# A change to a kernel

A Trainium2 kernel in raw Bass. Each change is traced through the code before it is run; then its result is given, and at the end why.

## The inputs

From the reference program:

~~~python
kernel_name = 'mk_gnn_preln_d1_gnn_r64_40eea1'
~~~

The reference program's inputs, by name, type and shape:

~~~text
x: float32 [100000, 128]
src: int32 [25000]
dst: int32 [25000]
edge_attr_64: float32 [25000, 64]
L0_gnn_msg_w1: float32 [192, 128]
L0_gnn_msg_b1: float32 [128]
L0_gnn_msg_w2: float32 [128, 128]
L0_gnn_msg_b2: float32 [128]
L0_gnn_upd_w1: float32 [256, 128]
L0_gnn_upd_b1: float32 [128]
L0_gnn_upd_w2: float32 [128, 128]
L0_gnn_upd_b2: float32 [128]
~~~

## The kernel

This version passes the check below. Parts that the changes do not touch are left out, as marked.

~~~python
import concourse.bass as bass
from concourse import mybir
from concourse.alu_op_type import AluOpType as ALU
from contextlib import ExitStack
def bass_preln_gnn(
    nc: bass.Bass,
    x: bass.AP,
    src: bass.AP,
    dst: bass.AP,
    edge_attr: bass.AP,
    msg_w1: bass.AP,
    msg_b1: bass.AP,
# ... lines 13 to 19 left out
):
    f32 = mybir.dt.float32
    bf16 = mybir.dt.bfloat16
    i32 = mybir.dt.int32
    ACT = mybir.ActivationFunctionType
    AX = mybir.AxisListType
    NODES, D = x.shape
    EDGES, DE = edge_attr.shape
    EPS = 1e-5
    P = 128
    T = 16
    GN = P * T
    C = 4
    GE = P * C
    Q = T // 4
    G = -(-NODES // GN)
    LAST = G - 1
    R = 4
    QV = 2
    TV = 9
    AHEAD = 2
    assert 2 * DE == P and C == 4 and T == 16 and 8 < TV < 12
    assert G == -(-EDGES // GE) and LAST % R == 0
    NODE_LAST = NODES - GN
    EDGE_LAST = EDGES - GE
    CARRY_LAST = EDGE_LAST - 1 - (LAST - 1) * GE
# ... lines 46 to 51 stand in the diff
    SW = EDGES // SB
    FLAT = 4 * SW + (4 + SB) * GE + 2
    assert SW * SB == EDGES
    ctx = ExitStack()
    with ctx:
        def sb(name, shape, dt=f32):
            return ctx.enter_context(nc.sbuf_tensor(name, shape, dt))
        def ps(name):
            return ctx.enter_context(nc.psum_tensor(name, [P, 512], f32))
        def sem(name):
            return ctx.enter_context(nc.semaphore(name))
        mask_dram = nc.dram_tensor("mask_dram", [G, GE], bf16, kind="Internal").ap()
        src_sorted = nc.dram_tensor("src_sorted", [EDGES, 1], i32, kind="Internal").ap()
        dst_sorted = nc.dram_tensor("dst_sorted", [EDGES, 1], i32, kind="Internal").ap()
        erow_dram = nc.dram_tensor("erow_dram", [G * GE, D], f32, kind="Internal").ap()
        attr_sorted = nc.dram_tensor("attr_sorted", [EDGES, DE], f32, kind="Internal").ap()
        W1a = sb("W1a", [D, D])
# ... lines 69 to 82 stand in the diff
        xin = [sb(f"xin{s}", [P, T, D]) for s in range(R)]
        y = [sb(f"y{s}", [P, T, D]) for s in range(2)]
        hT = [sb(f"hT{s}", [D, 512]) for s in range(2)]
        uT = [sb(f"uT{q}", [D, 4, P]) for q in range(Q)]
        xs = [sb(f"xs{s}", [P, C, D]) for s in range(R)]
        xd = [sb(f"xd{s}", [P, C, D]) for s in range(R)]
        ys = [sb(f"ys{s}", [P, C, D]) for s in range(2)]
        yd = [sb(f"yd{s}", [P, C, D]) for s in range(2)]
        ea = [sb(f"ea{s}", [P, C, DE]) for s in range(2)]
        mask = [sb(f"mask{s}", [P, GE], bf16) for s in range(2)]
        run = [sb(f"run{s}", [D, GE]) for s in range(2)]
        hsT, hdT, eaT = sb("hsT", [D, GE]), sb("hdT", [D, GE]), sb("eaT", [P, 2 * P])
        zT, ueT = sb("zT", [D, GE]), sb("ueT", [D, C, P])
# ... lines 96 to 103 left out
        DEXT = FLAT - GE - 2
        dext = flat[0:G, DEXT:DEXT + GE + 2].bitcast(i32)
        d_prev, d_cur, d_next = dext[:, 0:GE], dext[:, 1:GE + 1], dext[:, 2:GE + 2]
        srow = ueT[0:G, :, :].rearrange("g c p -> g (c p)").bitcast(i32)
        gidx = sb("gidx", [G, 1], i32)
# ... lines 109 to 120 stand in the diff
        skip = sb("skip", [P, 1])
        flags = sb("flags", [1, 2], i32)
        bT = [ps("bT0"), ps("bT1")]
# ... lines 124 to 129 stand in the diff
        s_store = [sem(f"s_store{s}") for s in range(R)]
        s_keep = [sem(f"s_keep{s}") for s in range(R)]
        s_scat = [sem(f"s_scat{s}") for s in range(R)]
        s_late, s_back = sem("s_late"), sem("s_back")
        s_w, s_dext, s_srow, s_mstore = sem("s_w"), sem("s_dext"), sem("s_srow"), sem("s_mstore")
        s_fill, s_ident, s_iota = sem("s_fill"), sem("s_ident"), sem("s_iota")
        s_idc, s_bad = sem("s_idc"), sem("s_bad")
        s_sorted_keys = sem("s_sorted_keys")
        s_flag_ps, s_flag = sem("s_flag_ps"), sem("s_flag")
        s_mrow, s_idf, s_idx_ps, s_idx = sem("s_mrow"), sem("s_idf"), sem("s_idx_ps"), sem("s_idx")
        s_w2t_ps, s_w2t, s_v_ps, s_v = sem("s_w2t_ps"), sem("s_w2t"), sem("s_v_ps"), sem("s_v")
        s_ln = sem("s_ln")
        s_root = sem("s_root")
        s_tiles_stats = sem("s_tiles_stats")
        s_y = sem("s_y")
        s_ye = sem("s_ye")
        s_y2, s_y3 = sem("s_y2"), sem("s_y3")
        v_c2 = sem("v_c2")
        s_c2 = sem("s_c2")
        p_hT, p_ea, p_hs, p_hd = sem("p_hT"), sem("p_ea"), sem("p_hs"), sem("p_hd")
        p_pre, p_z, p_m, p_out, p_oute = (sem(n) for n in ("p_pre", "p_z", "p_m", "p_out", "p_oute"))
# ... lines 151 to 156 stand in the diff
        dst_blk = flat[0:G, 0:SW].bitcast(i32)
        pos_blk = flat[0:G, SW:2 * SW]
        cmp_a, cmp_b = flat[0:G, 2 * SW:3 * SW], flat[0:G, 3 * SW:4 * SW]
        base_f = 4 * SW
        own = flat[0:G, base_f:base_f + GE]
        own_b = flat[0:G, base_f + GE:base_f + 2 * GE]
# ... lines 163 to 168 stand in the diff
        def filled(i, k, slots):
            return (R // slots) * i + k // slots + 1
        def node_rows(t, base):
            return t[bass.ds(base, GN), :].rearrange("(p t) d -> p t d", t=T)
        def attr_rows(t, base):
# ... lines 174 to 183 stand in the diff
        def _(sp):
# ... lines 185 to 201 stand in the diff
                for b in range(SB):
                    if b:
                        sp.wait_ge(r_step, 4 * GE * b)
                    sp.dma_start(dst_blk, dst[b * SW:(b + 1) * SW].partition_broadcast(G)).then_inc(r_blk, 16)
                sp.wait_ge(r_rank, 1)
                def attr_column(c):
                    rest = edge_attr[0:LAST * GE, :].rearrange("(g n) d -> g n d", n=GE)[:, c, :]
                    sp.dma_start(attr_row[0:LAST, :], rest).then_inc(r_row, 16)
                    sp.dma_start(attr_row[LAST:G, :], edge_attr[bass.ds(c + EDGE_LAST, 1), :]).then_inc(r_row, 16)
                attr_column(0)
                with sp.Fori(1, GE) as c:
                    sp.wait_ge(r_scat, c * 48)
                    attr_column(c)
# ... lines 215 to 227 stand in the diff
            def load_edges(g, base, s):
                m = mask_dram[bass.ds(g, 1), :].rearrange("a n -> (a n)")
                sp.dma_start(mask[s][:, :], m.partition_broadcast(P)).then_inc(s_ea[s], 16)
                with sp.If(unsorted != 0):
                    sp.dma_start(ea[s][:, :, :], attr_rows(attr_sorted, base)).then_inc(s_ea[s], 16)
                with sp.If(unsorted == 0):
# ... lines 234 to 236 left out
            def keep_rows(g, s):
                sp.wait_ge(v_oute, g + 1)
                sp.dma_start(erow_dram[bass.ds(g * GE, GE), :].rearrange("(p c) d -> p c d", c=C),
                             xd[s][:, :, :]).then_inc(s_keep[s], 16)
# ... lines 241 to 272 left out
            for k in range(R):
                sp.wait_ge(s_keep[k], 16 * (LAST // R))
                sp.wait_ge(s_store[k], 16 * (LAST // R + Q * (k == 0)))
        @block.gpsimd
        def _(pool):
            def carry_wait(n=0):
                pool.tensor_tensor(out=pad[:, n:n + 1], in0=ident[0:1, 0:1], in1=ident[0:1, 0:1], op=ALU.add)
# ... lines 280 to 291 stand in the diff
                pool.iota(pos_blk, pattern=[[1, SW]], base=0, channel_multiplier=0,
                          allow_small_or_imprecise_dtypes=True).then_inc(r_iota, 1)
                pool.iota(own, pattern=[[1, GE]], base=0, channel_multiplier=0,
                          allow_small_or_imprecise_dtypes=True).then_inc(r_iota, 1)
                pool.wait_ge(r_rank, 1)
                pool.wait_ge(s_srow, 32)
                with pool.Fori(0, GE) as c:
                    pool.wait_ge(r_row, (c + 1) * 32)
                    pool.tensor_copy(rank_col, rank[:, bass.ds(c, 1)]).then_inc(r_col, 1)
                    pool.tensor_copy(src_col, srow[:, bass.ds(c, 1)]).then_inc(r_col, 1)
                    pool.tensor_copy(dst_col, dext[:, bass.ds(c + 1, 1)]).then_inc(r_col, 1)
                    pool.wait_ge(r_col, 3 * (c + 1))
                    carry_wait()
                    off = bass.IndirectOffsetOnAxis(rank_col, 0)
                    pool.indirect_dma_start(attr_sorted, off, attr_row, None).then_inc(r_scat, 16)
                    pool.indirect_dma_start(src_sorted, off, src_col, None).then_inc(r_scat, 16)
# ... lines 308 to 313 stand in the diff
                                            bass.IndirectOffsetOnAxis(in_idx[:, g, n, c:c + 1], 0)).then_inc(s_src[g % R], 16)
            def scatter(g, table):
# ... lines 316 to 326 stand in the diff
                    if old >= 0:
                        pool.wait_ge(s_ye, 2 * old + 1)
                    gather(0, xs[n % R], n)
                    if old >= 0:
# ... lines 331 to 336 stand in the diff
                    scatter(g - 1, row_idx)
            pool.wait_ge(v_oute, G)
            pool.wait_ge(s_store[LAST % R], 16 * (LAST // R + Q))
# ... lines 340 to 352 stand in the diff
                    pool.wait_ge(s_back, 16 * (g + 1))
                    pool.wait_ge(s_oi, g + 1)
                    carry_wait()
                    for c in range(C):
                        pool.indirect_dma_start(out, bass.IndirectOffsetOnAxis(o_idx[:, c:c + 1], 0), xd[0][:, c, :], None,
# ... lines 358 to 371 stand in the diff
                        last.then_inc(s_y3, 1)
            def norm_edges(s, r, js):
                for j in js:
                    t, tile, k = (xs[r], ys, j) if j < C else (xd[r], yd, j - C)
                    last = nc.scalar.activation(tile[s][:, k, :], t[:, k, :], ACT.Identity,
# ... lines 377 to 389 stand in the diff
                nc.scalar.activation(st_root[:, j], st_v[:, j], ACT.Sqrt).then_inc(s_root, 1)
            root(0, slice(0, T))
            act.wait_ge(s_w2t_ps, 1)
# ... lines 393 to 405 stand in the diff
            def evac_u(g, k):
                act.wait_ge(p_pre, Q * g + k + 1)
                nc.scalar.activation(uT[k][:, :, :].rearrange("d c p -> d (c p)"), bP[0][:, :], ACT.Relu,
                                     bias=c1[:, 0:1]).then_inc(a_u, 1)
            def group(i, k):
                g, s = R * i + k, k % 2
                more = not isinstance(g, int) or g < LAST
                act.wait_ge(p_hT, Q * g + 2)
                relu_scaled(hT[1][:, :], bT[1][:, :]).then_inc(a_hT, 1)
                act.wait_ge(p_ea, g + 1)
                nc.scalar.activation(eaT[:, :], bM[:, 0:2 * P], ACT.Copy).then_inc(a_ea, 1)
# ... lines 417 to 437 left out
                nc.scalar.activation(ueT[:, :, :].rearrange("d c p -> d (c p)"), run[s][:, :], ACT.Relu,
                                     bias=c1[:, 0:1]).then_inc(a_ue, 1)
                if more:
                    act.wait_ge(s_ln, LN * (g + 3))
                    norm_edges(1 - s, (k + 1) % R, range(0, C))
                evac_u(g, 3)
                if more:
                    norm_edges(1 - s, (k + 1) % R, range(C, NE))
                    act.wait_ge(p_hT, Q * g + 5)
                    relu_scaled(hT[0][:, :], bT[0][:, :]).then_inc(a_hT, 1)
                    norm_tiles(1 - s, (k + 1) % R, range(TV, T - 4))
            for g in range(G):
# ... lines 450 to 538 stand in the diff
                V_.tensor_tensor(out=st_dif[:, j], in0=st[:, j, 1], in1=st[:, j, 4], op=ALU.subtract).then_inc(s_ln, 1)
                V_.scalar_tensor_tensor(out=st_q[:, j], in0=st[:, j, 2], scalar=float(D) * EPS, in1=st[:, j, 5],
                                        op0=ALU.add, op1=ALU.add).then_inc(s_ln, 1)
                V_.tensor_tensor(out=st_sum[:, j], in0=st[:, j, 1], in1=st[:, j, 4], op=ALU.add).then_inc(s_ln, 1)
                dve.wait_ge(s_ln, n + 1)
                V_.tensor_tensor(out=st_dd[:, j], in0=st_dif[:, j], in1=st_dif[:, j], op=ALU.mult).then_inc(s_ln, 1)
                dve.wait_ge(s_ln, n + 3)
                V_.tensor_scalar(mean[s][:, j], st_sum[:, j], 0.5, None, ALU.mult).then_inc(s_ln, 1)
                dve.wait_ge(s_ln, n + 4)
                V_.scalar_tensor_tensor(out=st_v[:, j], in0=st_dd[:, j], scalar=float(D) / 4, in1=st_q[:, j],
                                        op0=ALU.mult, op1=ALU.add).then_inc(s_ln, 1)
# ... lines 550 to 579 left out
            def norm(g, r, q, start=None):
                s = r % 2
                start = 4 * q if start is None else start
                for k in range(start, min(4 * q + 4, TV)):
                    last = norm_tile(s, r, k)
                last.then_inc(s_y, 1)
            dense_tiles = slice(0, T)
            dve.wait_ge(s_x[0], 16)
            stats(0, range(T)).then_inc(s_tiles_stats, 1)
            ln_variance(0, 0, dense_tiles)
            ln_inverse(0, dense_tiles)
            ln_newton1(0, dense_tiles)
# ... lines 592 to 600 stand in the diff
            ln_variance(1, 0, edge_tiles)
            ln_inverse(1, edge_tiles)
# ... lines 603 to 636 stand in the diff
                    dve.wait_ge(v_c2, g + 1)
                if q >= 2:
                    dve.wait_ge((s_y2, s_y3)[q - 2], g + 1)
                o = xin[r][:, 4 * q:4 * q + 4, :].rearrange("p t d -> p (t d)")
                V_.tensor_tensor(out=o, in0=bO[q % 2][:, :], in1=o, op=ALU.add).then_inc(v_out, 1)
            def group(i, k):
                g, s = R * i + k, k % 2
                more = not isinstance(g, int) or g < LAST
                if more:
                    nxt = (k + 1) % R
                    dve.wait_ge(s_x[nxt], 16 * filled(i, k + 1, R))
                    dve.wait_ge(s_ln, LN * (g + 2))
# ... lines 649 to 669 left out
                if more:
                    ln_rstd(g + 2, 1 - s)
                    wait(dve, p_hT, Q * g)
                    dve.wait_ge(s_ln, LN * (g + 3) - 2)
                    norm_tile(1 - s, (k + 1) % R, 0)
                    ln_starts(g + 2, 1 - s, g + 1)
                    norm_tile(1 - s, (k + 1) % R, 1)
# ... lines 677 to 682 stand in the diff
                    with_c2(g + 1, (k + 1) % R)
                add_out(g, k % R, 2)
                if not more:
                    add_out(g, k % R, 3)
                dve.wait_ge(p_oute, g + 1)
                o = xd[k % R][:, :, :]
# ... lines 689 to 716 stand in the diff
                return last
            def quarter(s, q):
                return [y[s][:, k, :] for k in range(4 * q, 4 * q + 4)]
            def update(g, k, h):
                pe.wait_ge(a_hT, Q * g + k + 1)
# ... lines 722 to 739 stand in the diff
                pe.wait_ge(s_y, (Q - 1) * g + 2)
                wait(pe, a_hT, Q * g)
                pe.wait_ge(s_ea[s], 32 * filled(i, k, 2))
                wait(pe, v_run, g)
                transposed(bT[1], quarter(s, 1)).then_inc(p_hT, 1)
                transposed(bM, [ea[s][:, c:c + 2, :].rearrange("p c d -> p (c d)") for c in range(0, C, 2)]).then_inc(p_ea, 1)
                wait(pe, a_u, Q * g)
                update(g, 0, hT[0])
                pe.wait_ge(s_ye, 2 * g + 1)
                pe.wait_ge(a_hT, Q * g + 1)
                transposed(bT[0], [ys[s][:, c, :] for c in range(C)]).then_inc(p_hs, 1)
                pe.wait_ge(s_y, (Q - 1) * g + 3)
                pe.wait_ge(s_y2, g + 1)
                pe.wait_ge(a_hT, Q * g + 2)
                transposed(bT[1], quarter(s, 2)).then_inc(p_hT, 1)
                pe.wait_ge(a_ea, g + 1)
                wait(pe, a_z, g)
                for h in range(2):
                    mm(bP[1][:, :].rearrange("d (j h p) -> d j h p", j=2, h=2)[:, :, h, :], W1b[h][:, :],
                       eaT[:, :].rearrange("d (j p) -> d j p", j=2), start=h == 0, stop=False)
                pe.wait_ge(a_hs, g + 1)
                mm(bP[1][:, :], W1a[:, :], hsT[:, :], start=False, stop=True).then_inc(p_z, 1)
                pe.wait_ge(a_u, Q * g + 1)
                update(g, 1, hT[1])
                pe.wait_ge(s_ye, 2 * g + 2)
                transposed(bT[0], [yd[s][:, c, :] for c in range(C)]).then_inc(p_hd, 1)
# ... lines 766 to 772 stand in the diff
                pe.wait_ge(a_hd, g + 1)
# ... lines 774 to 779 stand in the diff
                pe.wait_ge(v_out, Q * g + 1)
                bias(bO[0], g)
                pe.wait_ge(a_u, Q * g + 3)
                update(g, 3, hT[1])
                output(bO[0], uT[2], True).then_inc(p_out, 1)
                if more:
                    pe.wait_ge(s_y, (Q - 1) * g + 4)
# ... lines 787 to 792 stand in the diff
                if more:
                    update_edges()
                pe.wait_ge(v_out, Q * g + 2)
                bias(bO[1], g)
                pe.wait_ge(a_u, Q * g + 4)
                output(bO[1], uT[3], True).then_inc(p_out, 1)
# ... lines 799 to 820 left out
~~~

## The check

Each version is built for the chip and then run in the instruction-level simulator with its race detector on. The run must end, and the outputs must be finite and agree with the reference within bounds. A version can fail by a data race, a semaphore race, a deadlock, NaN or inf, wrong values, a read of memory that it has not written, or a refusal by the build. The simulator fills memory that was never written with NaN and refuses most reads of bytes that still belong to an earlier tile.

## Change 1, to the kernel above

~~~diff
--- before.py
+++ after.py
@@ -46,6 +46,8 @@
     FAR = 1 << 20
     SQD = float(D) ** 0.5
     NT = T + 2 * C
+    NB = 65
+    FIRST = 2 * AHEAD * C
     LN = 12
     NE = 6
     SB = 10
@@ -69,14 +71,14 @@
         W1b = [sb(f"W1b{h}", [P, D]) for h in range(2)]
         W2, W2T, U1b, V = sb("W2", [D, D]), sb("W2T", [D, D]), sb("U1b", [D, D]), sb("V", [D, D])
         U1a, U2 = sb("U1a", [D, D]), sb("U2", [D, D])
-        b1, b2, c1 = sb("b1", [D, 1]), sb("b2", [D, 3]), sb("c1", [D, 1])
-        c2 = sb("c2", [3, 2 * D])
-        c2_hi, c2_mid, c2_lo = (sb(n, [3, 2 * D], bf16) for n in ("c2_hi", "c2_mid", "c2_lo"))
-        c2_rest, c2_rest2, c2_sum, c2_sum2 = (sb(n, [3, 2 * D]) for n in ("c2_rest", "c2_rest2", "c2_sum", "c2_sum2"))
+        b1, b2, c1 = sb("b1", [D, 1]), sb("b2", [D, NB]), sb("c1", [D, 1])
+        c2 = sb("c2", [P, 2 * D])
+        c2_hi, c2_mid, c2_lo = (sb(n, [NB, 2 * D], bf16) for n in ("c2_hi", "c2_mid", "c2_lo"))
+        c2_rest, c2_rest2 = (sb(n, [NB, 2 * D]) for n in ("c2_rest", "c2_rest2"))
         c2_parts = sb("c2_parts", [P, 4, D], bf16)
         vb_parts = sb("vb_parts", [P, D], bf16)
         ones_b = sb("ones_b", [P, GE], bf16)
-        c2_rows = sb("c2_rows", [P, D])
+        c2_rows = c2[:, 0:D]
         ident = sb("ident", [P, P])
         ones = sb("ones", [P, P])
         pad = sb("pad", [1, 2])
@@ -109,12 +111,14 @@
         bound = sb("bound", [G, 1])
         lastg = sb("lastg", [G, 1])
         far_flag = sb("far_flag", [G, 1])
-        sf, df, wf = hsT[0:G, :], hdT[0:G, :], zT[0:G, :]
-        same_next, bad, first = (uT[n][0:G, :, :].rearrange("g c p -> g (c p)") for n in range(1, Q))
+        dkey = hdT[0:G, :]
+        raw = run[0][0:FIRST, 0:P].bitcast(i32)
+        rawf = run[0][0:FIRST, P:2 * P]
         bad_sum = sb("bad_sum", [G, 2])
         mrow = sb("mrow", [G, GE], bf16)
         in_idx, out_idx = sb("in_idx", [P, G, 2, C], i32), sb("out_idx", [P, G, C], i32)
         starts = sb("starts", [P, G, C])
+        first_idx = sb("first_idx", [P, 2, AHEAD, C], i32)
         row_idx = sb("row_idx", [P, G, C], i32)
         o_idx = sb("o_idx", [P, C], i32)
         rank_col, src_col, dst_col = (o_idx[0:G, n:n + 1] for n in range(3))
@@ -124,6 +128,7 @@
         bP = [ps("bP0"), ps("bP1")]
         bO = [ps("bO0"), ps("bO1")]
         bM, bE = ps("bM"), ps("bE")
+        late_ps = bE[:, C * G:C * G + 1]
         s_x = [sem(f"s_x{s}") for s in range(R)]
         s_ea = [sem(f"s_ea{s}") for s in range(2)]
         s_src = [sem(f"s_src{s}") for s in range(R)]
@@ -151,6 +156,8 @@
         a_hT, a_ea, a_hs, a_hd, a_u, a_z, a_ue = (sem(n) for n in ("a_hT", "a_ea", "a_hs", "a_hd", "a_u", "a_z", "a_ue"))
         v_run, v_out, v_oute = sem("v_run"), sem("v_out"), sem("v_oute")
         v_init = sem("v_init")
+        s_raw, s_rawf, s_first_ps, s_first = sem("s_raw"), sem("s_rawf"), sem("s_first_ps"), sem("s_first")
+        s_again, s_gathered, s_zero = sem("s_again"), sem("s_gathered"), sem("s_zero")
         r_blk, r_step, r_rank, r_row, r_scat, r_dma = (sem(n) for n in ("r_blk", "r_step", "r_rank", "r_row", "r_scat", "r_dma"))
         r_iota, r_col = sem("r_iota"), sem("r_col")
         s_skip, s_oi = sem("s_skip"), sem("s_oi")
@@ -163,6 +170,7 @@
         part = flat[0:G, base_f + 2 * GE:base_f + 2 * GE + SB * GE].rearrange("p (b c) -> p b c", b=SB)
         rank = flat[0:G, base_f + (2 + SB) * GE:base_f + (3 + SB) * GE].bitcast(i32)
         attr_row = cmp_a[:, 0:DE]
+        sf, df, wf, same_next, bad, first = (part[:, n, :] for n in range(6))
         def wait(eng, s, count):
             if not (isinstance(count, int) and count <= 0):
                 eng.wait_ge(s, count)
@@ -174,10 +182,10 @@
             return t[bass.ds(base, GE), :].rearrange("(c p) d -> p c d", c=C)
         def col(v):
             return v.rearrange("(n a) -> n a", a=1)
-        W_LOADS = 14 * 16
+        W_LOADS = 13 * 16
         def plus_c2(eng, t):
             n = t.shape[1]
-            return eng.tensor_tensor(out=t, in0=t, in1=c2_rows[:, :].rearrange("p (a d) -> p a d", a=1).to_broadcast([P, n, D]),
+            return eng.tensor_tensor(out=t, in0=t, in1=c2_rows.rearrange("p (a d) -> p a d", a=1).to_broadcast([P, n, D]),
                                      op=ALU.add)
         block = ctx.enter_context(nc.Block())
         @block.sync
@@ -185,17 +193,21 @@
             def load_x(base, s):
                 sp.dma_start(xin[s][:, :, :], node_rows(x, base)).then_inc(s_x[s], 16)
             def load_keys(d):
-                mid = bass.AP(tensor=d.tensor, offset=d.offset + GE - 1, ap=[[GE, LAST - 1], [1, GE + 2]])
-                sp.dma_start(dext[1:LAST, :], mid).then_inc(s_dext, 16)
+                for a, b in ((1, 33), (33, LAST)):
+                    mid = bass.AP(tensor=d.tensor, offset=d.offset + a * GE - 1, ap=[[GE, b - a], [1, GE + 2]])
+                    sp.dma_start(dext[a:b, :], mid).then_inc(s_dext, 16)
                 sp.dma_start(dext[0:1, 1:GE + 2], d[0:GE + 1].rearrange("(a n) -> a n", a=1)).then_inc(s_dext, 16)
                 sp.dma_start(dext[LAST:G, 0:GE + 1], d[EDGE_LAST - 1:EDGES].rearrange("(a n) -> a n", a=1)).then_inc(s_dext, 16)
             def load_src(v):
                 sp.dma_start(srow[0:LAST, :], v[0:LAST * GE].rearrange("(g n) -> g n", n=GE)).then_inc(s_srow, 16)
                 sp.dma_start(srow[LAST:G, :], v[EDGE_LAST:EDGES].rearrange("(g n) -> g n", n=GE)).then_inc(s_srow, 16)
+            for n, d in enumerate((src, dst)):
+                sp.dma_start(raw[n * AHEAD * C:(n + 1) * AHEAD * C, :],
+                             d[0:AHEAD * GE].rearrange("(m p) -> m p", p=P)).then_inc(s_raw, 16)
             sp.wait_ge(s_fill, 2)
             load_keys(dst)
+            load_x(0, 0)
             load_src(src)
-            load_x(0, 0)
             sp.wait_ge(s_flag, 1)
             unsorted = sp.value_load(flags[0:1, 0:1])
             with sp.If(unsorted != 0):
@@ -215,13 +227,16 @@
                 sp.wait_ge(r_scat, GE * 48)
                 load_keys(dst_sorted.rearrange("n a -> (n a)"))
                 load_src(src_sorted.rearrange("n a -> (n a)"))
-                sp.wait_ge(s_dext, 96)
+                sp.wait_ge(s_dext, 128)
                 sp.wait_ge(s_srow, 64)
-            sp.wait_ge(s_dext, 48)
+            sp.wait_ge(s_dext, 64)
             sp.wait_ge(s_srow, 32)
             sp.sem_inc(s_sorted_keys, 1)
             load_x(GN, 1)
             load_x(2 * GN, 2)
+            with sp.If(unsorted != 0):
+                sp.wait_ge(s_again, AHEAD * 2 * C * 16)
+            sp.sem_inc(s_gathered, 1)
             sp.wait_ge(s_mrow, 1)
             sp.dma_start(mask_dram, mrow[:, :]).then_inc(s_mstore, 16)
             sp.wait_ge(s_mstore, 16)
@@ -280,12 +295,34 @@
             pool.memset(dext[:, 0:1], -1).then_inc(s_fill, 1)
             pool.memset(dext[:, GE + 1:GE + 2], FAR).then_inc(s_fill, 1)
             pool.iota(gidx[:, :], pattern=[[0, 1]], base=0, channel_multiplier=1).then_inc(s_iota, 1)
+            pool.memset(b2[:, :], 0.0).then_inc(s_zero, 1)
             pool.memset(ident[:, :], 0.0).then_inc(s_ident, 1)
             pool.memset(ones[:, :], 1.0).then_inc(s_ident, 1)
             pool.wait_ge(s_ident, 2)
             pool.affine_select(out=ident[:, :], in_=ident[:, :], compare_op=ALU.not_equal, fill=1.0,
                                base=0, pattern=[[-1, P]], channel_multiplier=1).then_inc(s_ident, 1)
             pool.wait_ge(s_ident, 3)
+            def first_gather(g):
+                for n, t in enumerate((xs[g], xd[g])):
+                    for c in range(C):
+                        pool.indirect_dma_start(t[:, c, :], None, x,
+                                                bass.IndirectOffsetOnAxis(first_idx[:, n, g, c:c + 1], 0)).then_inc(s_src[g], 16)
+            def split_biases():
+                pool.wait_ge(s_w, W_LOADS)
+                pool.wait_ge(s_v, 2)
+                pool.tensor_copy(c2_hi[:, :], c2[0:NB, :]).then_inc(s_c2, 1)
+                pool.wait_ge(s_c2, 1)
+                pool.tensor_tensor(out=c2_rest[:, :], in0=c2[0:NB, :], in1=c2_hi[:, :], op=ALU.subtract).then_inc(s_c2, 1)
+                pool.wait_ge(s_c2, 2)
+                pool.tensor_copy(c2_mid[:, :], c2_rest[:, :]).then_inc(s_c2, 1)
+                pool.wait_ge(s_c2, 3)
+                pool.tensor_tensor(out=c2_rest2[:, :], in0=c2_rest[:, :], in1=c2_mid[:, :], op=ALU.subtract).then_inc(s_c2, 1)
+                pool.wait_ge(s_c2, 4)
+                pool.tensor_copy(c2_lo[:, :], c2_rest2[:, :]).then_inc(s_c2, 1)
+            pool.wait_ge(s_first, 1)
+            first_gather(0)
+            split_biases()
+            first_gather(1)
             pool.wait_ge(s_flag, 1)
             unsorted = pool.value_load(flags[0:1, 0:1])
             with pool.If(unsorted != 0):
@@ -308,6 +345,13 @@
                     pool.indirect_dma_start(dst_sorted, off, dst_col, None).then_inc(r_scat, 16)
                     pool.wait_ge(r_scat, (c + 1) * 48)
                     carry_wait(1)
+                pool.wait_ge(s_idx, 3)
+                for g in range(AHEAD):
+                    pool.wait_ge(s_src[g], 2 * C * 16)
+                    for n, t in enumerate((xs[g], xd[g])):
+                        for c in range(C):
+                            pool.indirect_dma_start(t[:, c, :], None, x,
+                                                    bass.IndirectOffsetOnAxis(in_idx[:, g, n, c:c + 1], 0)).then_inc(s_again, 16)
             def gather(n, t, g):
                 for c in range(C):
                     pool.indirect_dma_start(t[:, c, :], None, x,
@@ -316,11 +360,7 @@
                 for c in range(C):
                     pool.indirect_dma_start(out, bass.IndirectOffsetOnAxis(table[:, g, c:c + 1], 0), xd[g % R][:, c, :], None,
                                             bounds_check=NODES - 1, oob_is_err=False).then_inc(s_scat[g % R], 16)
-            pool.wait_ge(s_idx, 2)
-            for g in range(AHEAD):
-                gather(0, xs[g % R], g)
-                gather(1, xd[g % R], g)
-            pool.wait_ge(s_idx, 5)
+            pool.wait_ge(s_idx, 3)
             for g in range(G):
                 n, old = g + AHEAD, g + AHEAD - R
                 if n < G:
@@ -331,6 +371,10 @@
                         pool.wait_ge(s_scat[n % R], 16 * C * (old // R + 1))
                         pool.wait_ge(s_keep[n % R], 16 * (old // R + 1))
                     gather(1, xd[n % R], n)
+                if g == 1:
+                    pool.wait_ge(s_idx, 5)
+                    pool.wait_ge(s_flag, 2)
+                    late = pool.value_load(flags[0:1, 1:2])
                 if g > 0:
                     pool.wait_ge(v_oute, g)
                     pool.wait_ge(s_store[(g - 1) % R], 16 * ((g - 1) // R + 1))
@@ -340,13 +384,10 @@
             for k in range(R):
                 pool.wait_ge(s_scat[k], 16 * C * (LAST // R))
             scatter(LAST, out_idx)
-            for k in range(R):
-                pool.wait_ge(s_scat[k], 16 * C * (LAST // R + (k == 0)))
-            pool.wait_ge(s_flag, 2)
-            late = pool.value_load(flags[0:1, 1:2])
             with pool.If(late != 0):
                 for k in range(R):
                     pool.wait_ge(s_keep[k], 16 * (LAST // R))
+                    pool.wait_ge(s_scat[k], 16 * C * (LAST // R + (k == 0)))
                 with pool.Fori(0, LAST) as g:
                     pool.tensor_copy(o_idx[:, :], out_idx[:, g, :]).then_inc(s_oi, 1)
                     pool.dma_start(xd[0][:, :, :], erow_dram[bass.ds(g * GE, GE), :].rearrange("(p c) d -> p c d", c=C)).then_inc(s_back, 16)
@@ -358,14 +399,18 @@
                                                 bounds_check=NODES - 1, oob_is_err=False).then_inc(s_late, 16)
                     pool.wait_ge(s_late, 16 * C * (g + 1))
                     carry_wait(1)
+            for k in range(R):
+                pool.wait_ge(s_scat[k], 16 * C * (LAST // R + (k == 0)))
         @block.scalar
         def _(act):
             def relu_scaled(o, i):
                 return nc.scalar.activation(o, i, ACT.Relu, scale=SQD)
-            def norm_tiles(s, r, js):
+            def norm_tiles(s, r, js, first=False):
                 for j in js:
                     last = nc.scalar.activation(y[s][:, j, :], xin[r][:, j, :], ACT.Identity,
                                                 scale=rstd[s][:, j:j + 1], bias=shift[s][:, j:j + 1])
+                    if first and j in (3, 7, TV - 1):
+                        last.then_inc(s_y, 1)
                     if j == 3 * T // 4 - 1:
                         last.then_inc(s_y2, 1)
                     if j == T - 1:
@@ -377,13 +422,12 @@
                                                 scale=rstd[s][:, T + j:T + j + 1], bias=shift[s][:, T + j:T + j + 1])
                     if k == C - 1:
                         last.then_inc(s_ye, 1)
-            act.wait_ge(s_dext, 48)
-            act.wait_ge(v_init, 4)
-            for t, v in ((W2[:, :], msg_w2), (U1b[:, :], upd_w1[D:2 * D, :]), (b2[:, 0:1], col(msg_b2)), (b2[:, 1:2], col(msg_b2)),
-                         (b2[:, 2:3], col(msg_b2)), (b1[:, :], col(msg_b1)), (c1[:, :], col(upd_b1)),
+            act.wait_ge(s_zero, 1)
+            act.wait_ge(v_init, 2)
+            for t, v in ((W2[:, :], msg_w2), (U1b[:, :], upd_w1[D:2 * D, :]), (b2[:, 0:1], col(msg_b2)), (b2[:, 32:33], col(msg_b2)),
+                         (b2[:, 64:65], col(msg_b2)), (U1a[:, :], upd_w1[0:D, :]), (c1[:, :], col(upd_b1)),
                          (W1a[:, :], msg_w1[0:D, :]), (W1b[0][0:DE, :], msg_w1[D:D + DE, :]), (W1b[1][DE:P, :], msg_w1[D:D + DE, :]),
-                         (U1a[:, :], upd_w1[0:D, :]), (U2[:, :], upd_w2),
-                         (c2[:, 0:D], upd_b2.partition_broadcast(3)), (c2_rows[:, :], upd_b2.partition_broadcast(P))):
+                         (b1[:, :], col(msg_b1)), (U2[:, :], upd_w2), (c2[:, 0:D], upd_b2.partition_broadcast(P))):
                 act.dma_start(t, v).then_inc(s_w, 16)
             def root(chain, j=slice(0, NT)):
                 act.wait_ge(s_ln, LN * chain + 6)
@@ -393,13 +437,20 @@
             nc.scalar.activation(W2T[:, :], bM[:, 0:D], ACT.Copy).then_inc(s_w2t, 1)
             act.wait_ge(s_v_ps, 1)
             nc.scalar.activation(V[:, :], bE[:, 0:D], ACT.Copy).then_inc(s_v, 1)
-            nc.scalar.activation(c2[:, D:2 * D], bE[0:3, D:2 * D], ACT.Copy).then_inc(s_v, 1)
+            nc.scalar.activation(c2[0:NB, D:2 * D], bE[0:NB, D:2 * D], ACT.Copy).then_inc(s_v, 1)
             act.wait_ge(s_v, 2)
             act.wait_ge(s_w, W_LOADS)
+            act.wait_ge(s_ln, LN)
+            norm_tiles(0, 0, range(0, T // 2), True)
             act.wait_ge(p_hT, 1)
             relu_scaled(hT[0][:, :], bT[0][:, :]).then_inc(a_hT, 1)
-            act.wait_ge(s_ln, LN)
-            norm_tiles(0, 0, range(TV, T - 4))
+            norm_tiles(0, 0, range(T // 2, T - 4), True)
+            act.wait_ge(v_init, 5)
+            act.wait_ge(s_c2, 5)
+            for row, t in ((0, c2_hi), (32, c2_mid), (64, c2_lo)):
+                nc.scalar.activation(vb_parts[row:row + 1, :], t[row:row + 1, D:2 * D], ACT.Copy).then_inc(s_c2, 1)
+                nc.scalar.activation(c2_parts[row:row + 1, :, :], t[row:row + 1, 0:D].rearrange("p (a d) -> p a d", a=1)
+                                     .to_broadcast([1, 4, D]), ACT.Copy).then_inc(s_c2, 1)
             root(1, slice(T, NT))
             act.wait_ge(s_ln, 2 * LN)
             norm_edges(0, 0, range(NE))
@@ -450,89 +501,29 @@
                 group(g // R, g % R)
         @block.vector
         def _(dve):
-            nc.vector.memset(run[1][:, :], 0.0).then_inc(v_init, 1)
-            nc.vector.memset(ones_b[:, :], 1.0).then_inc(v_init, 1)
             for h in range(2):
                 nc.vector.memset(W1b[h][:, :], 0.0).then_inc(v_init, 1)
+            nc.vector.memset(ones_b[:, :], 1.0).then_inc(v_init, 1)
+            nc.vector.memset(vb_parts[:, :], 0.0).then_inc(v_init, 1)
+            dve.wait_ge(s_raw, 32)
+            nc.vector.tensor_copy(rawf, raw).then_inc(s_rawf, 1)
             nc.vector.memset(c2_parts[:, :, :], 0.0).then_inc(v_init, 1)
-            nc.vector.memset(vb_parts[:, :], 0.0).then_inc(v_init, 1)
+            dve.wait_ge(s_first_ps, 1)
+            nc.vector.tensor_copy(first_idx[:, :, :, :].rearrange("p n g c -> p (n g c)"), bT[1][:, 0:FIRST]).then_inc(s_first, 1)
+            nc.vector.memset(run[1][:, :], 0.0).then_inc(v_init, 1)
             def stats(r, js):
                 for j in js:
                     t, k = (xin[r], j) if j < T else (xs[r], j - T) if j < T + C else (xd[r], j - T - C)
                     last = nc.vector.bn_stats(st[:, j, :], t[:, k, :])
                 return last
-            dve.wait_ge(s_dext, 48)
+            dve.wait_ge(s_dext, 64)
             dve.wait_ge(s_fill, 2)
             nc.vector.tensor_tensor(out=bad, in0=d_cur, in1=d_next, op=ALU.is_gt).then_inc(s_idc, 1)
             dve.wait_ge(s_idc, 1)
             nc.vector.reduce_sum(bad_sum[:, 0:1], bad, axis=AX.X).then_inc(s_bad, 1)
             dve.wait_ge(s_flag_ps, 1)
             nc.vector.tensor_copy(flags[0:1, 0:1], bE[0:1, 0:1]).then_inc(s_flag, 1)
-            dve.wait_ge(s_flag, 1)
-            unsorted = dve.value_load(flags[0:1, 0:1])
-            with dve.If(unsorted != 0):
-                dve.wait_ge(r_iota, 2)
-                dve.wait_ge(s_iota, 1)
-                nc.vector.tensor_copy(df[:, :], d_cur).then_inc(r_dma, 1)
-                nc.vector.tensor_scalar(bound[:, :], gidx[:, :], float(GE), float(EDGE_LAST), ALU.mult, ALU.min).then_inc(r_dma, 1)
-                dve.wait_ge(r_dma, 2)
-                nc.vector.tensor_scalar(own, own, bound[:, 0:1], None, ALU.add).then_inc(r_dma, 1)
-                dve.wait_ge(r_dma, 3)
-                for b in range(SB):
-                    dve.wait_ge(r_blk, 16 * (b + 1))
-                    nc.vector.tensor_scalar(own_b, own, float(b * SW), None, ALU.subtract).then_inc(r_dma, 1)
-                    dve.wait_ge(r_dma, b + 4)
-                    def count_column(c):
-                        n = c * 4 + b * 4 * GE
-                        wait(dve, r_step, n)
-                        nc.vector.tensor_scalar(cmp_a, dst_blk, df[:, bass.ds(c, 1)], 32768.0, ALU.subtract, ALU.mult).then_inc(r_step, 1)
-                        dve.wait_ge(r_step, n + 1)
-                        nc.vector.scalar_tensor_tensor(out=cmp_b, in0=cmp_a, scalar=own_b[:, bass.ds(c, 1)], in1=pos_blk,
-                                                       op0=ALU.subtract, op1=ALU.add).then_inc(r_step, 1)
-                        dve.wait_ge(r_step, n + 2)
-                        nc.vector.tensor_scalar(cmp_a, cmp_b, 0.0, None, ALU.is_lt).then_inc(r_step, 1)
-                        dve.wait_ge(r_step, n + 3)
-                        nc.vector.reduce_sum(part[:, b, bass.ds(c, 1)], cmp_a, axis=AX.X).then_inc(r_step, 1)
-                    count_column(0)
-                    with dve.Fori(1, GE) as c:
-                        count_column(c)
-                    dve.wait_ge(r_step, (b + 1) * 4 * GE)
-                nc.vector.reduce_sum(own_b, part.rearrange("p b c -> p c b"), axis=AX.X).then_inc(r_dma, 1)
-                dve.wait_ge(r_dma, SB + 4)
-                nc.vector.tensor_copy(rank, own_b).then_inc(r_rank, 1)
-            dve.wait_ge(s_sorted_keys, 1)
-            dve.wait_ge(s_iota, 1)
             V_ = nc.vector
-            V_.tensor_copy(sf[:, :], srow[:, :]).then_inc(s_idf, 1)
-            V_.tensor_copy(df[:, :], d_cur).then_inc(s_idf, 1)
-            V_.tensor_tensor(out=same_next, in0=d_cur, in1=d_next, op=ALU.is_equal).then_inc(s_idc, 1)
-            V_.tensor_tensor(out=mrow[:, :], in0=d_cur, in1=d_prev, op=ALU.is_equal).then_inc(s_mrow, 1)
-            def index_table(n, t, bank):
-                dve.wait_ge(s_idx_ps, n + 1)
-                V_.tensor_copy(t.rearrange("p g c -> p c g"),
-                               bank[:, 0:C * G].rearrange("p (c g) -> p c g", c=C)).then_inc(s_idx, 1)
-            index_table(0, in_idx[:, :, 0, :], bT[0])
-            index_table(1, in_idx[:, :, 1, :], bT[1])
-            V_.tensor_scalar(bound[:, :], gidx[:, :], float(GN), float(GN), ALU.mult, ALU.add).then_inc(s_idc, 1)
-            V_.tensor_scalar(lastg[:, :], gidx[:, :], float(LAST), float(FAR), ALU.is_equal, ALU.mult).then_inc(s_idc, 1)
-            dve.wait_ge(s_idc, 4)
-            V_.tensor_scalar(bound[:, :], bound[:, :], float(NODE_LAST), lastg[:, 0:1], ALU.min, ALU.add).then_inc(s_idc, 1)
-            dve.wait_ge(s_idf, 2)
-            V_.scalar_tensor_tensor(out=wf[:, :], in0=same_next, scalar=float(FAR), in1=df[:, :],
-                                    op0=ALU.mult, op1=ALU.add).then_inc(s_idf, 1)
-            V_.tensor_tensor(out=first, in0=d_cur, in1=d_prev, op=ALU.not_equal).then_inc(s_idf, 1)
-            dve.wait_ge(s_idc, 5)
-            V_.tensor_scalar(bad, df[:, :], bound[:, 0:1], None, ALU.is_ge).then_inc(s_idc, 1)
-            dve.wait_ge(s_idc, 6)
-            V_.reduce_sum(bad_sum[:, 1:2], bad, axis=AX.X).then_inc(s_bad, 1)
-            index_table(2, out_idx[:, :, :], bP[0])
-            index_table(3, starts[:, :, :], bP[1])
-            dve.wait_ge(s_flag_ps, 2)
-            V_.tensor_copy(flags[0:1, 1:2], bO[1][0:1, 0:1]).then_inc(s_flag, 1)
-            V_.tensor_scalar(skip[:, :], bO[1][:, 0:1], 1.0, float(FAR), ALU.min, ALU.mult).then_inc(s_skip, 1)
-            dve.wait_ge(s_skip, 1)
-            V_.tensor_scalar(row_idx[:, :, :].rearrange("p g c -> p c g"),
-                             bP[0][:, 0:C * G].rearrange("p (c g) -> p c g", c=C), skip[:, 0:1], None, ALU.add).then_inc(s_idx, 1)
             def ln_variance(chain, s, j=slice(0, NT)):
                 n = LN * chain
                 dve.wait_ge(s_tiles_stats, 1 if j.stop == T else 2 * chain)
@@ -592,9 +583,52 @@
             ln_newton2(0, dense_tiles)
             ln_rstd(0, 0, dense_tiles, 2)
             ln_shift(0, 0, dense_tiles)
-            dve.wait_ge(s_ln, LN - 1)
-            for q in range(Q - 1):
-                norm(0, 0, q)
+            dve.wait_ge(s_flag, 1)
+            unsorted = dve.value_load(flags[0:1, 0:1])
+            with dve.If(unsorted != 0):
+                dve.wait_ge(r_iota, 2)
+                dve.wait_ge(s_iota, 1)
+                nc.vector.tensor_copy(dkey, d_cur).then_inc(r_dma, 1)
+                nc.vector.tensor_scalar(bound[:, :], gidx[:, :], float(GE), float(EDGE_LAST), ALU.mult, ALU.min).then_inc(r_dma, 1)
+                dve.wait_ge(r_dma, 2)
+                nc.vector.tensor_scalar(own, own, bound[:, 0:1], None, ALU.add).then_inc(r_dma, 1)
+                dve.wait_ge(r_dma, 3)
+                for b in range(SB):
+                    dve.wait_ge(r_blk, 16 * (b + 1))
+                    nc.vector.tensor_scalar(own_b, own, float(b * SW), None, ALU.subtract).then_inc(r_dma, 1)
+                    dve.wait_ge(r_dma, b + 4)
+                    def count_column(c):
+                        n = c * 4 + b * 4 * GE
+                        wait(dve, r_step, n)
+                        nc.vector.tensor_scalar(cmp_a, dst_blk, dkey[:, bass.ds(c, 1)], 32768.0, ALU.subtract, ALU.mult).then_inc(r_step, 1)
+                        dve.wait_ge(r_step, n + 1)
+                        nc.vector.scalar_tensor_tensor(out=cmp_b, in0=cmp_a, scalar=own_b[:, bass.ds(c, 1)], in1=pos_blk,
+                                                       op0=ALU.subtract, op1=ALU.add).then_inc(r_step, 1)
+                        dve.wait_ge(r_step, n + 2)
+                        nc.vector.tensor_scalar(cmp_a, cmp_b, 0.0, None, ALU.is_lt).then_inc(r_step, 1)
+                        dve.wait_ge(r_step, n + 3)
+                        nc.vector.reduce_sum(part[:, b, bass.ds(c, 1)], cmp_a, axis=AX.X).then_inc(r_step, 1)
+                    count_column(0)
+                    with dve.Fori(1, GE) as c:
+                        count_column(c)
+                    dve.wait_ge(r_step, (b + 1) * 4 * GE)
+                nc.vector.reduce_sum(own_b, part.rearrange("p b c -> p c b"), axis=AX.X).then_inc(r_dma, 1)
+                dve.wait_ge(r_dma, SB + 4)
+                nc.vector.tensor_copy(rank, own_b).then_inc(r_rank, 1)
+            dve.wait_ge(s_sorted_keys, 1)
+            dve.wait_ge(s_iota, 1)
+            def index_table(n, t, bank):
+                dve.wait_ge(s_idx_ps, n + 1)
+                V_.tensor_copy(t.rearrange("p g c -> p c g"),
+                               bank[:, 0:C * G].rearrange("p (c g) -> p c g", c=C)).then_inc(s_idx, 1)
+            V_.tensor_tensor(out=first, in0=d_cur, in1=d_prev, op=ALU.not_equal).then_inc(s_idf, 1)
+            V_.tensor_copy(sf, srow[:, :]).then_inc(s_idf, 1)
+            V_.tensor_copy(df, d_cur).then_inc(s_idf, 1)
+            V_.tensor_tensor(out=mrow[:, :], in0=d_cur, in1=d_prev, op=ALU.is_equal).then_inc(s_mrow, 1)
+            index_table(0, starts[:, :, :], bM)
+            index_table(1, in_idx[:, :, 0, :], bO[0])
+            index_table(2, in_idx[:, :, 1, :], bO[1])
+            dve.wait_ge(s_gathered, 1)
             dve.wait_ge(s_src[0], 2 * C * 16)
             edge_tiles = slice(T, NT)
             stats(0, range(T, NT)).then_inc(s_tiles_stats, 1)
@@ -603,34 +637,30 @@
             ln_newton1(1, edge_tiles)
             ln_newton2(1, edge_tiles)
             ln_rstd(1, 0, edge_tiles)
-            dve.wait_ge(s_idx, 4)
+            dve.wait_ge(s_idx, 1)
             ln_starts(1, 0, 0)
             ln_shift(1, 0, edge_tiles)
-            dve.wait_ge(s_w, W_LOADS)
-            dve.wait_ge(s_v, 2)
-            dve.wait_ge(s_ident, 2)
-            V_.tensor_copy(c2_hi[:, :], c2[:, :]).then_inc(s_c2, 1)
-            dve.wait_ge(s_c2, 1)
-            V_.tensor_tensor(out=c2_rest[:, :], in0=c2[:, :], in1=c2_hi[:, :], op=ALU.subtract).then_inc(s_c2, 1)
-            dve.wait_ge(s_c2, 2)
-            V_.tensor_copy(c2_mid[:, :], c2_rest[:, :]).then_inc(s_c2, 1)
-            dve.wait_ge(s_c2, 3)
-            V_.tensor_tensor(out=c2_rest2[:, :], in0=c2_rest[:, :], in1=c2_mid[:, :], op=ALU.subtract).then_inc(s_c2, 1)
-            dve.wait_ge(s_c2, 4)
-            V_.tensor_copy(c2_lo[:, :], c2_rest2[:, :]).then_inc(s_c2, 1)
-            dve.wait_ge(s_ident, 3)
-            V_.tensor_scalar(c2_sum[:, :], c2_hi[:, :], ident[0:3, 0:1], None, ALU.mult).then_inc(s_c2, 1)
-            dve.wait_ge(s_c2, 6)
-            V_.scalar_tensor_tensor(out=c2_sum2[:, :], in0=c2_mid[:, :], scalar=ident[0:3, 1:2], in1=c2_sum[:, :],
-                                    op0=ALU.mult, op1=ALU.add).then_inc(s_c2, 1)
-            dve.wait_ge(s_c2, 7)
-            dve.wait_ge(v_init, 6)
-            for n in range(5):
-                t, half = (vb_parts[0:3, :], slice(D, 2 * D)) if n == 4 else (c2_parts[0:3, n, :], slice(0, D))
-                last = V_.scalar_tensor_tensor(out=t, in0=c2_lo[:, half], scalar=ident[0:3, 2:3],
-                                               in1=c2_sum2[:, half], op0=ALU.mult, op1=ALU.add)
-            last.then_inc(s_c2, 1)
+            V_.tensor_tensor(out=same_next, in0=d_cur, in1=d_next, op=ALU.is_equal).then_inc(s_idc, 1)
+            V_.tensor_scalar(bound[:, :], gidx[:, :], float(GN), float(GN), ALU.mult, ALU.add).then_inc(s_idc, 1)
+            V_.tensor_scalar(lastg[:, :], gidx[:, :], float(LAST), float(FAR), ALU.is_equal, ALU.mult).then_inc(s_idc, 1)
+            dve.wait_ge(s_idc, 4)
+            V_.tensor_scalar(bound[:, :], bound[:, :], float(NODE_LAST), lastg[:, 0:1], ALU.min, ALU.add).then_inc(s_idc, 1)
+            dve.wait_ge(s_idf, 3)
+            V_.scalar_tensor_tensor(out=wf, in0=same_next, scalar=float(FAR), in1=df,
+                                    op0=ALU.mult, op1=ALU.add).then_inc(s_idf, 1)
+            dve.wait_ge(s_idc, 5)
+            V_.tensor_scalar(bad, df, bound[:, 0:1], None, ALU.is_ge).then_inc(s_idc, 1)
+            dve.wait_ge(s_idc, 6)
+            V_.reduce_sum(bad_sum[:, 1:2], bad, axis=AX.X).then_inc(s_bad, 1)
             with_c2(0, 0)
+            def scatter_tables():
+                index_table(3, out_idx[:, :, :], bE)
+                dve.wait_ge(s_flag_ps, 2)
+                V_.tensor_copy(flags[0:1, 1:2], late_ps[0:1, :]).then_inc(s_flag, 1)
+                V_.tensor_scalar(skip[:, :], late_ps, 1.0, float(FAR), ALU.min, ALU.mult).then_inc(s_skip, 1)
+                dve.wait_ge(s_skip, 1)
+                V_.tensor_scalar(row_idx[:, :, :].rearrange("p g c -> p c g"),
+                                 bE[:, 0:C * G].rearrange("p (c g) -> p c g", c=C), skip[:, 0:1], None, ALU.add).then_inc(s_idx, 1)
             def add_out(g, r, q):
                 dve.wait_ge(p_out, Q * g + q + 1)
                 if q == 0:
@@ -677,6 +707,8 @@
                     ln_shift(g + 2, 1 - s)
                     norm(g + 1, (k + 1) % R, 0, 2)
                 add_out(g, k % R, 1)
+                if g == 0:
+                    scatter_tables()
                 if more:
                     norm(g + 1, (k + 1) % R, 1)
                     norm(g + 1, (k + 1) % R, 2)
@@ -689,28 +721,28 @@
                 V_.tensor_tensor(out=o, in0=bE[:, :].rearrange("p (c d) -> p c d", c=C), in1=o, op=ALU.add).then_inc(v_oute, 1)
                 if more:
                     add_out(g, k % R, 3)
-            dve.wait_ge(v_init, 1)
+            dve.wait_ge(v_init, 6)
             for g in range(G):
                 group(g // R, g % R)
         @block.tensor
         def _(pe):
             mm = nc.tensor.matmul
             pe.wait_ge(s_ident, 3)
+            pe.wait_ge(s_rawf, 1)
+            nc.tensor.transpose(bT[1][:, 0:FIRST], rawf, ident[0:FIRST, 0:FIRST]).then_inc(s_first_ps, 1)
             pe.wait_ge(s_bad, 1)
             mm(bE[0:1, 0:1], bad_sum[:, 0:1], ones[0:G, 0:1], start=True, stop=True).then_inc(s_flag_ps, 1)
-            for n, (t, bank) in enumerate(((sf, bT[0]), (df, bT[1]), (wf, bP[0]), (first, bP[1]))):
-                pe.wait_ge(s_idf, n + 1)
-                for c in range(C):
-                    last = nc.tensor.transpose(bank[:, c * G:(c + 1) * G], t[:, c * P:(c + 1) * P], ident[0:G, 0:G])
-                last.then_inc(s_idx_ps, 1)
-            pe.wait_ge(s_bad, 2)
-            mm(bO[1][:, 0:1], ones[0:G, :], bad_sum[:, 1:2], start=True, stop=True).then_inc(s_flag_ps, 1)
             pe.wait_ge(s_w, W_LOADS)
             nc.tensor.transpose(bM[:, 0:D], W2[:, :], ident[:, :]).then_inc(s_w2t_ps, 1)
             pe.wait_ge(s_w2t, 1)
             pe.wait_ge(s_flag, 1)
             mm(bE[:, 0:D], W2T[:, :], U1b[:, :], start=True, stop=True)
-            mm(bE[0:3, D:2 * D], b2[:, :], U1b[:, :], start=True, stop=True).then_inc(s_v_ps, 1)
+            mm(bE[0:NB, D:2 * D], b2[:, :], U1b[:, :], start=True, stop=True).then_inc(s_v_ps, 1)
+            def index_columns(n, t, bank):
+                pe.wait_ge(s_idf, n + 1)
+                for c in range(C):
+                    last = nc.tensor.transpose(bank[:, c * G:(c + 1) * G], t[:, c * P:(c + 1) * P], ident[0:G, 0:G])
+                last.then_inc(s_idx_ps, 1)
             def transposed(bank, tiles):
                 for k, t in enumerate(tiles):
                     last = nc.tensor.transpose(bank[:, k * P:(k + 1) * P], t, ident[:, :])
@@ -722,18 +754,21 @@
                 mm(bP[0][:, :], U1a[:, :], h[:, :], start=True, stop=True).then_inc(p_pre, 1)
             def bias(bank, g):
                 if isinstance(g, int) and g == 0:
-                    pe.wait_ge(s_c2, 8)
-                    pe.wait_ge(v_init, 2)
+                    pe.wait_ge(s_c2, 11)
+                    pe.wait_ge(v_init, 3)
                 mm(bank[:, :], ones_b[:, 0:P], c2_parts[:, :, :].rearrange("n a d -> n (a d)"), start=True, stop=False)
             def output(bank, u, biased):
                 for c in range(4):
                     last = mm(bank[:, c * D:(c + 1) * D], u[:, c, :], U2[:, :], start=not biased, stop=not biased or c == 3)
                 return last
-            pe.wait_ge(s_idx, 5)
             pe.wait_ge(s_y, 1)
             transposed(bT[0], quarter(0, 0)).then_inc(p_hT, 1)
+            index_columns(0, first, bM)
+            index_columns(1, sf, bO[0])
+            index_columns(2, df, bO[1])
+            pe.wait_ge(s_first, 1)
             pe.wait_ge(s_v, 2)
-            pe.wait_ge(s_flag, 2)
+            pe.wait_ge(s_idx, 3)
             def group(i, k):
                 g, s = R * i + k, k % 2
                 more = not isinstance(g, int) or g < LAST
@@ -766,7 +801,7 @@
                 wait(pe, v_out, Q * g)
                 output(bO[0], uT[0], False).then_inc(p_out, 1)
                 if isinstance(g, int) and g == 0:
-                    pe.wait_ge(s_c2, 8)
+                    pe.wait_ge(s_c2, 11)
                 mm(bM[:, :], vb_parts[:, :], ones_b[:, :], start=True, stop=False)
                 pe.wait_ge(a_z, g + 1)
                 mm(bM[:, :], V[:, :], zT[:, :], start=False, stop=False)
@@ -774,6 +809,10 @@
                 mm(bM[:, :], U1a[:, :], hdT[:, :], start=False, stop=True).then_inc(p_m, 1)
                 pe.wait_ge(a_u, Q * g + 2)
                 update(g, 2, hT[0])
+                if g == 0:
+                    index_columns(3, wf, bE)
+                    pe.wait_ge(s_bad, 2)
+                    mm(late_ps, ones[0:G, :], bad_sum[:, 1:2], start=True, stop=True).then_inc(s_flag_ps, 1)
                 pe.wait_ge(s_y3, g + 1)
                 transposed(bT[1], quarter(s, 3)).then_inc(p_hT, 1)
                 output(bO[1], uT[1], False).then_inc(p_out, 1)
@@ -787,6 +826,8 @@
                     transposed(bT[0], quarter(1 - s, 0)).then_inc(p_hT, 1)
                 def update_edges():
                     wait(pe, v_oute, g)
+                    if g == 0:
+                        pe.wait_ge(s_idx, 5)
                     bias(bE, g)
                     pe.wait_ge(a_ue, g + 1)
                     output(bE, ueT, True).then_inc(p_oute, 1)
~~~

### Trace

1. The diff, in order.
- Constants: `NB = 65`, `FIRST = 16`. `b2` widens to NB columns and `c2` to P partitions; `c2_sum` and `c2_sum2` go; `c2_rows` becomes `c2[:, 0:D]`.
- Views: `dkey`, `raw`, `rawf`, `late_ps = bE[:, C*G]`; `sf`..`first` move into planes of `part`; `first_idx` is new.
- Semaphores: `s_raw`, `s_rawf`, `s_first_ps`, `s_first`, `s_again`, `s_gathered`, `s_zero`. `W_LOADS` drops to 13*16.
- SP: raw keys, key load split at row 33, new counts, `s_gathered`.
- Pool: `first_gather`, `split_biases`, regather when unsorted, tables awaited at g == 1, late path moved.
- ACT: loads reordered, tiles 0..11 of group 0 normalised here, rows 0/32/64 of the bias parts written.
- DVE: dense LN chain before the sort, tables reordered, `scatter_tables` in group 0.
- PE: raw transpose, `index_columns`, wf and late products in group 0.

2. Bias parts. Loads counted: W2, U1b, three b2, U1a, c1, W1a, two W1b, b1, U2, c2 = 13, matching `W_LOADS`. ACT waits `s_zero` 1 before the b2 columns and `v_init` 2, which is exactly the two W1b memsets. `mm(bE[0:NB, D:2*D], b2...)` gives b2·U1b on rows 0, 32, 64 and zeros between. Pool splits `c2[0:NB, :]` after `s_w` and `s_v` 2; both halves are written. `s_c2` reaches 5 on Pool, then ACT adds 6, giving the 11 that PE awaits. ACT waits `v_init` 5: W1b, W1b, ones_b, vb_parts, c2_parts. Hi, mid, lo on three rows against ones sum to the same bias. All PSUM reads here are on ACT or DVE, none on Pool. Closed.

3. Raw indices. Rows n*8 + g*4 + c of `raw` hold 128 keys each; the transpose yields columns in n, g, c order, the layout of `first_idx`. Column c, partition p is edge g*512 + c*128 + p, agreeing with `(c p)`. Chain: `s_raw` 32, `s_rawf` 1, `s_first_ps` 1, `s_first` 1. PE rewrites bT[1] only after `s_first` 1. `run[0]` is reused by group 0 after `s_first_ps`.

4. Unsorted input: can stale rows survive? Pool waits `s_src[g]` 128 for each g, then regathers with `s_again`, total 2*2*4*16 = 256, equal to SP's `AHEAD * 2 * C * 16`. SP then raises `s_gathered`, awaited by DVE before edge stats. Pool's `s_idx` 3 depends on `s_sorted_keys`, which SP raises beforehand, so no cycle. Ordered.

5. Key counts: two middle DMAs and two ends give 64; a second load gives 128. The rows 1..32 and 33..LAST-1 join without gap provided LAST exceeds 33; G's value is not printed.

6. Moved scratch. `DEXT` = 4*SW + 13*GE; `part` spans 4*SW + 2*GE to 4*SW + 12*GE; `rank` follows it. The six planes meet neither keys nor rank. The first use of `bad` precedes ranking on DVE and its sum is observed through `s_flag_ps`; the ranking sum is finished before `first` is written. The definition of `flat` is in left-out lines, and no printed line shows it sharing bytes with a group buffer.

7. Table counts. `s_idf`: first 1, sf 2, df 3, wf 4, matching `index_columns` n+1 for n = 0..3. `s_idx`: starts 1, in_idx 2 and 3, out_idx 4, row_idx 5. `ln_starts` waits 1, Pool's gathers 3, scatters 5. `s_idc`: bad 1, same_next 2, bound 3, lastg 4, bound 5, bad 6, as awaited. bM was read into W2T before the first table overwrites it (`s_w2t` 1). PE waits `s_idx` 3 before group 0 uses bM, bO[0], bO[1].

8. `s_y` now has two producers. Can DVE's increment satisfy a wait meant for ACT's? ACT gives three at j = 3, 7, 8. DVE's first is `norm(1, ...)` in group 0, after the edge chain that needs `root(1)`. ACT issues `root(1)` behind all of those tiles, and the Trainium skill (PSUM page) states that ScalarE's queue is strict FIFO. Thus 1..3 come from ACT and 4 onward from DVE; group 1's wait is 3*0 + 4. Tiles 9..11 also come from ACT and j == 11 gives `s_y2`.

9. `with_c2(0, 0)` changes xin[0], and the `s_w` wait printed ahead of it on DVE was removed. Are c2_rows present, and has ACT finished reading xin[0]? DVE passed `s_idx_ps` 1, which PE raises after its `s_w` W_LOADS wait, so the bias rows have landed. The `root(1)` result orders ACT's tiles 0..11 first; tiles 12..15 lie behind `s_y3` in `add_out`. The body of `with_c2` is left out, but `add_out` and the unbiased outputs indicate quarters 0 and 1. Both questions close.

10. bE in group 0. PE transposes wf into bE, raises `s_idx_ps` 4, and immediately writes `late_ps` in the same bank. Could DVE's `index_table(3, out_idx, bE)` read beside that matmul? The Trainium skill (PSUM page) makes any TensorE write against a VectorE read in one bank and quadrant an error. `scatter_tables()` follows `add_out(g, k % R, 1)`, which waits `p_out` 2. PE raises that in `output(bO[1], uT[1], False).then_inc(p_out, 1)`, issued after the late matmul, and the skill's TensorE page says matmuls complete in program order. The late product is therefore complete before DVE reads. No overlap remains.

11. The other end: PE's `update_edges` waits `s_idx` 5 before `bias(bE, 0)`. The row_idx op is DVE's last bE read there, following the flag and skip reads in its FIFO. The earlier bE use (V, bias) was read by ACT before `s_v` 2. C*G + 1 must be within 512 columns; the earlier four-column tables fit one bank with G ≤ 128, and G = 128 is excluded because LAST % 4 == 0.

12. Deadlock at startup? Pool makes ident before waiting `s_first`. DVE reaches `s_flag` through PE's `s_bad` 1. PE's V product needs `s_w` and `s_w2t`; ACT first runs `root(0)`, supplied by DVE's chain 0, which needs only xin[0] and `s_flag_ps` 1. Pool's `s_v` 2 follows, then `s_c2` 5 releases ACT's `root(1)`. PE's `s_y` 1 comes from ACT before ACT waits `p_hT` 1. At Pool's g == 1, gathers for n = 3 precede `s_idx` 5; DVE reaches it with `s_src[1]` already supplied. No cycle.

13. Late path. `late` loads after `s_flag` 2. Inside the If, `s_scat` and `s_keep` are awaited before xd[0] is reused; when it is skipped, the same scatter waits stand after it.

14. Space: two 2*D fp32 tiles and c2_rows disappear, against 62 floats in b2 and small first_idx, so use falls.

15. Forecast: every count and reused bank traced closes. The riskiest new access is the late product beside the table read in bE, closed by `dve.wait_ge(p_out, Q * g + q + 1)`. What remains open is the left-out definition of `flat`. A pass is expected.

Verdict before the run: it passes the check (chance of passing: 82 in 100).

### Result

The version passed the check.

## Why change 1 passed

A near version failed with a data race:

~~~text
RaceCondition: Serialization hazard (Pool instruction with Q7 core 2 reading SBUF partitions 32-47 then Pool instruction with Q7 core 0 reading SBUF partitions 32-47): the earlier instruction completes at semaphore $106 >= 128 and engine Pool has only waited for $106 >= 0 when the current instruction issues; two Q7 cores both reading, or both writing, the same 16 SBUF partitions at the same time can corrupt data and hang the Pool engine (seen on trn2 hardware). Make the Pool engine wait for the earlier instruction's completion before it issues the current one.
Earlier instruction:
[cut]
~~~

From that version to this one:

~~~diff
--- before.py
+++ after.py
@@ -311,5 +311,4 @@
                 pool.wait_ge(s_w, W_LOADS)
                 pool.wait_ge(s_v, 2)
-                pool.wait_ge(v_init, 6)
                 pool.tensor_copy(c2_hi[:, :], c2[0:NB, :]).then_inc(s_c2, 1)
                 pool.wait_ge(s_c2, 1)
@@ -321,9 +320,4 @@
                 pool.wait_ge(s_c2, 4)
                 pool.tensor_copy(c2_lo[:, :], c2_rest2[:, :]).then_inc(s_c2, 1)
-                pool.wait_ge(s_c2, 5)
-                for row, t in ((0, c2_hi), (32, c2_mid), (64, c2_lo)):
-                    pool.tensor_copy(vb_parts[row:row + 1, :], t[row:row + 1, D:2 * D]).then_inc(s_c2, 1)
-                    pool.tensor_copy(c2_parts[row:row + 1, :, :], t[row:row + 1, 0:D].rearrange("p (a d) -> p a d", a=1)
-                                     .to_broadcast([1, 4, D])).then_inc(s_c2, 1)
             pool.wait_ge(s_first, 1)
             first_gather(0)
@@ -452,4 +446,10 @@
             relu_scaled(hT[0][:, :], bT[0][:, :]).then_inc(a_hT, 1)
             norm_tiles(0, 0, range(T // 2, T - 4), True)
+            act.wait_ge(v_init, 5)
+            act.wait_ge(s_c2, 5)
+            for row, t in ((0, c2_hi), (32, c2_mid), (64, c2_lo)):
+                nc.scalar.activation(vb_parts[row:row + 1, :], t[row:row + 1, D:2 * D], ACT.Copy).then_inc(s_c2, 1)
+                nc.scalar.activation(c2_parts[row:row + 1, :, :], t[row:row + 1, 0:D].rearrange("p (a d) -> p a d", a=1)
+                                     .to_broadcast([1, 4, D]), ACT.Copy).then_inc(s_c2, 1)
             root(1, slice(T, NT))
             act.wait_ge(s_ln, 2 * LN)
~~~

The change most easily breaks where Pool's bias split runs beside an unfinished gather. `first_gather(0)` issues 2*C = 8 indirect DMAs, each adding 16 to `s_src[0]`, so the last ends at 128. `split_biases()` follows with no wait on that semaphore.

The gather reads its `first_idx` offsets over all 128 partitions, so core 2 reads 32-47. In the near version Pool then ran `pool.tensor_copy(vb_parts[row:row + 1, :], t[row:row + 1, D:2 * D])` for row 32. Cores count from the operand's start, so core 0 read 32-47. The message gives the same pair of cores, "completes at semaphore $106 >= 128" and a wait of only 0. The semaphore is likely `s_src[0]`; the earlier instruction is cut.

The passing version keeps on Pool only copies and subtractions that start at partition 0, such as `pool.tensor_copy(c2_hi[:, :], c2[0:NB, :])`, so each core stays on its own 16 partitions. Rows 0, 32 and 64 go through `nc.scalar.activation` after `act.wait_ge(v_init, 5)` and `act.wait_ge(s_c2, 5)`.

The deciding rule, two cores reading the same 16 partitions, comes from the message. The Trainium skill's GPSIMD page supports only that consecutive Pool instructions are no barrier between cores.

On a chip. No chip run of this version is shown, and a pass in the simulator leaves that open.

The trace in hindsight. Step 2 came nearest: it saw Pool split `c2[0:NB, :]` and ACT write the three rows, recounting to 5 + 6 = 11, but never asked why those rows had to leave Pool while `first_gather(0)` was in flight. Step 15 named the late product in bE as riskiest; step 10 closes that soundly through `p_out` 2, yet the near run broke elsewhere. Step 9 rested on a guess about the left-out `with_c2`, step 6 on the left-out `flat`, and step 5 left LAST above 33 open. The pass settles these for the simulator's run. The late branch and the unsorted branch are not shown to have been taken.

To carry over. When compute is added on Pool after an indirect DMA that Pool has not waited for, map each operand's cores from its start partition; a start such as 32 puts a different core on partitions the gather's offset read still covers.
